# A change to a kernel

A Trainium2 kernel in raw Bass. Each change is traced through the code before it is run; then its result is given, and at the end why.

## The inputs

From the reference program:

~~~python
kernel_name = 'mk_prb_d2_jaxref_r4_6b225a'
~~~

The reference program's inputs, by name, type and shape:

~~~text
L0_attn_x: float32 [2, 2048, 256]
L0_attn_c_attn_w: float32 [256, 768]
L0_attn_c_attn_b: float32 [768]
L0_attn_c_proj_w: float32 [256, 256]
L0_attn_c_proj_b: float32 [256]
L0_ffn_ln_g: float32 [256]
L0_ffn_ln_b: float32 [256]
L0_ffn_abel_w: float32 [256, 256]
L0_ffn_abel_b: float32 [256]
L0_ffn_gate_w_moe: float32 [256, 8]
L0_ffn_gate_b_moe: float32 [8]
L0_ffn_w1: float32 [8, 256, 1024]
L0_ffn_b1: float32 [8, 1024]
L0_ffn_w2: float32 [8, 1024, 256]
L0_ffn_b2: float32 [8, 256]
L0_ffn_gens: float32 [3, 256, 256]
L0_ffn_mix_w: float32 [512, 1]
L0_ffn_mix_b: float32 [1]
L1_attn_in_proj_w: float32 [1024, 256]
L1_attn_conv_w: float32 [512, 1, 4]
L1_attn_conv_b: float32 [512]
L1_attn_x_proj_w: float32 [48, 512]
L1_attn_dt_proj_w: float32 [512, 16]
L1_attn_dt_proj_b: float32 [512]
L1_attn_A_log: float32 [512, 16]
L1_attn_D: float32 [512]
L1_attn_out_proj_w: float32 [256, 512]
L1_ffn_weight: float32 [256, 256]
L1_ffn_alpha: float32 [1]
L1_ffn_bias: float32 [256]
~~~

## The kernel

This version passes the check below. Parts that the changes do not touch are left out, as marked.

~~~python
from contextlib import ExitStack
import concourse.bass as bass
from concourse import mybir
F32 = mybir.dt.float32
BF16 = mybir.dt.bfloat16
I32 = mybir.dt.int32
ALU = mybir.AluOpType
ACT = mybir.ActivationFunctionType
AX = mybir.AxisListType
ds = bass.ds
P = 128
B, S, D = 2, 2048, 256
T = B * S
NT = T // P
KD = D // P
H, HS = 16, 16
SCALE = float(HS) ** -0.5
E, DF = 8, 4 * D
KF = DF // P
NROT = 3
EPS = 1e-5
CH = 512
TPC = CH // P
NC = T // CH
CPB = S // CH
QT = S // P
HG = 4
NG = B * H // HG
# ... lines 29 to 39 left out
NS = 16
RANK = D // 16
# ... lines 42 to 49 stand in the diff
SPLIT = 8
TWICE = 2
DEEP = 3
class Chain:
    def __init__(self, eng, sem):
        self.eng, self.sem, self.base, self.turn, self.n = eng, sem, 0, 0, 0
    def enter(self, turn):
        self.base, self.n, self.turn = self.base + self.n, 0, turn
    def leave(self, turns, per):
        assert self.n == per, (self.n, per)
        self.base, self.turn, self.n = self.base + turns * per, 0, 0
    def mark(self, ins):
        ins.then_inc(self.sem, 1)
        self.n += 1
        return self.base + self.turn + self.n
    def link(self, ins):
        self.eng.wait_ge(self.sem, self.mark(ins))
    def straight(self):
        self.base, self.n = self.base + self.n, 0
    def settle(self):
        self.eng.wait_ge(self.sem, self.base + self.turn + self.n)
# ... lines 71 to 82 left out
NM, NE = len(MU), len(EU)
STEPS = NE // HG
# ... lines 85 to 129 left out
    number, bank, before, last = {}, {}, {}, {}
    for i, (job, b) in enumerate(out):
        number[job], bank[job], before[job] = i, b, last.get(b, -1) + 1
        last[b] = i
    return number, bank, before
# ... lines 135 to 141 stand in the diff
        def sb(name, shape, dt=F32, at=ctx):
            return at.enter_context(nc.sbuf_tensor(name, shape, dt))
        def sem(name):
            return ctx.enter_context(nc.semaphore(name))
        def dram(name, shape, dt=F32):
            return nc.dram_tensor(name, shape, dt, kind="Internal").ap()
# ... lines 148 to 151 left out
        def rows(t):
            return t.rearrange("(t p) d -> p t d", p=P)
        def fat(t):
            return t.rearrange("(k p) n -> p k n", p=P)
        qk_d = dram("qk_parts", [3, 2, NG * GR, S], BF16)
        v_d = dram("v_rows", [T, D])
        xr_d = dram("residual_rows", [T, D])
        ab_d = dram("abel_rows", [T, D])
        at_d = dram("attn_rows", [T, D])
# ... lines 161 to 168 stand in the diff
        ones_r = sb("ones_r", [1, P])
        inw = sb("inw", [P, KD, 2 * INNER])
# ... lines 171 to 178 left out
        m0 = ExitStack()
# ... lines 180 to 182 left out
        lng = sb("lng", [P, 2, KD], at=m0)
        slot = sb("slot", [P, NT, TOPK], I32, at=m0)
        wt = sb("wt", [P, TOPK, NT], at=m0)
        eid = sb("eid", [P, NBLK], at=m0)
        eidi = sb("eidi", [P, NBLK], I32, at=m0)
        adot = sb("adot", [P, NT], at=m0)
        rwb = sb("rwb", [P, D], at=m0)
        rot = sb("rot", [P, KD, D], at=m0)
        tbb = sb("tbb", [P, 1, D], at=m0)
        alph = sb("alph", [P, 1], at=m0)
        tw = sb("tw", [P, KD, D], at=m0)
# ... lines 194 to 204 stand in the diff
        gb = sb("gb", [P, NROT, KD, D], at=m1)
        er = sb("er", [P, NROT, KD, D], at=m1)
# ... lines 207 to 209 left out
        nri = sb("nri", [P, 8], I32, at=m1)
        X1 = sb("X1", [P, NT // 2, D], at=m1)
# ... lines 212 to 233 left out
        X, XN = (X0, X1), (XN0, XN1)
# ... lines 235 to 238 left out
        onet = sb("onet", [P, NT], at=m1)
        run = sb("run", [P, E, NT], at=m1)
        blk = sb("blk", [P, NBLK], at=m1)
        blki = sb("blki", [P, NBLK], I32, at=m1)
        ex = sb("ex", [P, 6, E], at=m1)
        exi = sb("exi", [P, 2, E], I32, at=m1)
# ... lines 245 to 251 stand in the diff
        oT = sb("oT", [P, CH], at=m2)
        ao = sb("ao", [P, TPC, GR], at=m2)
# ... lines 254 to 281 stand in the diff
        inx = sb("inx", [P, DEEP, 3, TPC, D], at=m3)
        atT = sb("atT", [P, KD, CH], at=m3)
        mot = sb("mot", [P, 2, TPC, D], at=m3)
        moT = sb("moT", [P, KD, CH], at=m3)
        gz = sb("gz", [P, 2, TOPK, TPC], at=m3)
        ge = sb("ge", [P, 2, TPC], at=m3)
        gw = sb("gw", [P, 2, TOPK, TPC], at=m3)
# ... lines 289 to 347 left out
        s_full, s_free = sem("s_full"), sem("s_free")
        s_score, s_exp, s_pv, s_tri = sem("s_score"), sem("s_exp"), sem("s_pv"), sem("s_tri")
# ... lines 350 to 358 stand in the diff
        s_yg, s_ci = [sem(f"s_yg{i}") for i in range(DEEP)], [sem(f"s_ci{i}") for i in range(DEEP)]
        s_gz, s_ge, s_gw, s_mo0, s_mo, s_abg, s_base = (sem(n) for n in ("s_gz", "s_ge", "s_gw", "s_mo0", "s_mo", "s_abg", "s_base"))
# ... lines 361 to 373 left out
        def alone(eng):
            eng.sem_inc(s_alone, 1)
# ... lines 376 to 378 left out
        def _(sp):
            sp.dma_start(X0[:, :, :], x_t[:, 0:NT // 2, :]).then_inc(s_x[0], 16)
            sp.sem_inc(s_x2d, 16)
            sp.sem_inc(s_sent, 1)
            sp.sem_inc(s_qd, 64)
            sp.sem_inc(s_vd, 16)
            sp.sem_inc(s_ad, 16)
            sp.sem_inc(s_aod, 16)
            sp.dma_start(wqkv[:, :, :], fat(aw)).then_inc(s_w, 16)
# ... lines 388 to 418 left out
            def store_projected(b, c, n):
# ... lines 420 to 429 left out
                sp.dma_start(rows(xr_d)[:, ds(n * TPC, TPC), :], X[b][:, ds(c * TPC, TPC), :]).then_inc(s_xrd, 16)
# ... lines 431 to 450 left out
            def store_max(g, par, qc):
                sp.wait_ge(s_mr, g * CPB + (qc + 1))
                sp.dma_start(max_d[qc].rearrange("a (r q) -> r a q", q=P), n3[:, qc, :, :]).then_inc(s_md, 16)
                sp.wait_ge(s_md, (g * CPB + (qc + 1)) * 16)
                sp.dma_start(qs[par][ROWS:FULL, :, qc * CH:(qc + 1) * CH],
                             max_d[qc].rearrange("a (h n) -> a h n", h=HG)).then_inc(s_mrow[qc], 16)
            def load_rows(c):
# ... lines 458 to 464 stand in the diff
                    sp.wait_ge(s_vg, g + 1)
                    load_v(g + 1)
# ... lines 467 to 473 stand in the diff
                        store_max(g + 1, 1 - par, u[1])
                    if u[0] == "back":
                        sp.wait_ge(s_free, base + (r + 1))
# ... lines 477 to 480 left out
                if stack:
                    sp.wait_ge(s_pv, (g + 1) * STEPS + 2)
# ... lines 483 to 492 stand in the diff
            sp.dma_start(wpj[:, :, :], fat(pw)).then_inc(s_tw, 16)
            for dst, src in ((inw[:, :, :], fat(in_wt)), (cw[:, :, :], conv_w.rearrange("(k p) a t -> p k (a t)", p=P)), (cb[:, :], cols(conv_b)), (xpw[:, :, :], fat(xp_wt)), (dtw[2 * NS:, :], dt_wt),
                             (dtb[:, :], cols(dt_b)), (A[:, :, :], a_log.rearrange("(k p) n -> p k n", p=P)),
# ... lines 496 to 539 stand in the diff
                    sp.dma_start(inx[:, c % DEEP, k, :, :], src[:, c * TPC:(c + 1) * TPC, :]).then_inc(s_ci[c % DEEP], 16)
# ... lines 541 to 543 left out
            def store_rows(c):
                sp.wait_ge(s_res, c + 1)
                sp.dma_start(rows(x1_d)[:, c * TPC:(c + 1) * TPC, :], x1o[:, c % 2, :, :]).then_inc(s_co[c % 2], 16)
# ... lines 547 to 564 left out
            def finish(n):
                sp.dma_start(xo[:, :, :], rows(x1_d)[:, n * TPC:(n + 1) * TPC, :]).then_inc(s_xo, 16)
# ... lines 567 to 580 left out
        def _(pool):
            po = Chain(pool, c_pool)
# ... lines 583 to 591 left out
            for m in (idf, idb):
                pool.affine_select(out=m[:, :], in_=m[:, :], compare_op=ALU.not_equal, fill=1.0, base=0,
                                   pattern=[[-1, P]], channel_multiplier=1).then_inc(s_const, 1)
            pool.affine_select(out=mask_q[:, :], in_=mask_q[:, :], compare_op=ALU.is_ge, fill=MASKED, base=0,
                               pattern=[[-1, P]], channel_multiplier=1).then_inc(s_const, 1)
            for k in range(TAYLOR):
                pool.affine_select(out=kid[:, k, :, :], in_=kid[:, k, :, :], compare_op=ALU.not_equal,
                                   fill=float(k + 1), base=0, pattern=[[P, KD], [-1, D]],
                                   channel_multiplier=1).then_inc(s_const, 1)
            po.mark(pool.memset(onet[:, :], 1.0))
            po.link(pool.memset(tri[:, :], 1.0))
            po.mark(pool.affine_select(out=tri[:, :], in_=tri[:, :], compare_op=ALU.is_gt, fill=0.0, base=0,
                                       pattern=[[1, P]], channel_multiplier=-1))
            po.link(pool.iota(blki[:, :], pattern=[[1, NBLK]], base=0, channel_multiplier=0))
            pool.sem_inc(s_pos, 1)
            pool.wait_ge(s_w, 10 * 16)
            for n in range(NC):
                own = slice(n % CPB * TPC, (n % CPB + 1) * TPC)
                xr = X[n // CPB][:, own, :]
                pool.wait_ge(s_x2h, n + 1)
                po.link(pool.tensor_tensor(xr, xr, XN[n // CPB][:, own, :], ALU.add))
                pool.tensor_tensor(xr, xr, bpj[:, :, :].broadcast_to(BIG), ALU.add).then_inc(s_xr, 1)
                pool.wait_ge(s_ac, n + 2)
                pool.wait_ge(s_adot, n)
                pool.tensor_tensor(abm, ABc[:, :, :], mixw[:, 0:1, :].broadcast_to(BIG), ALU.mult).then_inc(s_abm, 1)
# ... lines 617 to 626 stand in the diff
            po.link(pool.memset(vg[:, :, :, :, HS:32], 0.0))
            po.link(pool.memset(vg[:, :, :, :, HS:HS + 1], 1.0))
            def spread(g, par):
                pool.wait_ge(s_vl, (g + 1) * 16)
                alone(pool)
                pool.tensor_copy(vg[:, par, :, :, 0:HS], vl[:, :, :].rearrange("p t (h d) -> p t h d", h=HG)).then_inc(s_vg, 1)
            def scatter(c):
# ... lines 634 to 641 left out
                pool.wait_ge(s_sct, (c + 1) * (16 * TPC * TOPK))
                pool.sem_inc(s_sent, 1)
            def triangles(g, qcs):
                for m, n in enumerate(DIAGONAL):
# ... lines 646 to 650 left out
                    t = Pt[:, n % PRING, q0:q0 + P]
# ... lines 652 to 658 stand in the diff
                    g = i * 2 + par
                    triangles(g, range(CPB - 1))
                    pool.wait_ge(s_pv, g * STEPS + 2)
# ... lines 662 to 665 left out
            triangles(NG - 2, range(CPB - 1))
            pool.wait_ge(s_pv, (NG - 2) * STEPS + 2)
            spread(NG - 1, 1)
            scatter(NG - 2)
            triangles(NG - 2, (CPB - 1,))
            triangles(NG - 1, range(CPB - 1))
# ... lines 672 to 683 stand in the diff
                    for k in range(TOPK):
                        i = c * TPC + t
                        pool.indirect_dma_start(yg[:, c % DEEP, t, k, :], None, ys_d[:, :],
                                                bass.IndirectOffsetOnAxis(ap=slot[:, i, k:k + 1], axis=0)).then_inc(s_yg[c % DEEP], 16)
            def base(c):
# ... lines 689 to 691 left out
            def biased(c):
# ... lines 693 to 695 left out
                pool.tensor_tensor(x1o[:, c % 2, :, :], x1c[:, :, :], tbb[:, :, :].broadcast_to(BIG), ALU.add).then_inc(s_x1b, 1)
# ... lines 697 to 717 left out
            for j in range(4):
                po.link(pool.affine_select(out=pick8[:, :, :], in_=pick8[:, :, :], compare_op=ALU.not_equal, fill=1.0,
                                           base=-32 * j, pattern=[[-8, 4], [-1, 8], [0, NS]], channel_multiplier=1))
            po.link(pool.affine_select(out=pickBC[:, :, :], in_=pickBC[:, :, :], compare_op=ALU.not_equal, fill=1.0,
                                       base=0, pattern=[[-NS, 2], [0, 8], [-1, NS]], channel_multiplier=1))
            po.link(pool.affine_select(out=fold[:, :, :], in_=fold[:, :, :], compare_op=ALU.is_ge, fill=0.0,
                                       base=0, pattern=[[P, 4], [-NS, 32]], channel_multiplier=1))
            po.link(pool.affine_select(out=fold[:, :, :], in_=fold[:, :, :], compare_op=ALU.is_ge, fill=0.0,
                                       base=NS - 1, pattern=[[-P, 4], [NS, 32]], channel_multiplier=-1))
# ... lines 727 to 787 left out
        def _(act):
# ... lines 789 to 804 left out
            def first_norm(n):
                act.wait_ge(s_var, 3 * (n // CPB) + 2)
                for t in range(TPC):
                    i = n * TPC + t
                    j = i % (NT // 2)
                    ins = act.activation(XN[n // CPB][:, j, :], X[n // CPB][:, j, :], ACT.Identity, bias=sm[:, 5, i:i + 1], scale=sm[:, 4, i:i + 1])
                ins.then_inc(s_xn, 1)
            def second_norm(n):
# ... lines 813 to 816 left out
                for t in range(TPC):
                    i = n * TPC + t
                    ins = act.activation(x2h[:, t, :], XN[n // CPB][:, i % (NT // 2), :], ACT.Copy, scale=sm[:, 10, i:i + 1])
# ... lines 820 to 849 left out
            def horner(k):
                for g in range(NROT):
                    act.wait_ge(s_hor, (TAYLOR - k) * NROT + g + 1)
                    act.activation(er[:, g, :, :], ps[:, 4 + g, :].rearrange("p (k n) -> p k n", k=KD), ACT.Copy,
                                   scale=1.0 / k).then_inc(s_hev, 1)
# ... lines 855 to 882 left out
            act.activation(rwb[:, :], ps[:, 5, 0:D], ACT.Copy).then_inc(s_rw, 1)
            act.sem_inc(s_exp, NE)
            act.sem_inc(s_oT, 1)
            def evict(g, qc, base, plan):
                act.wait_ge(s_pv, g * STEPS + (LAST_STEP[qc] + 1 + 2))
                before = [r for r, u in enumerate(ring_of(plan)) if u == ("back", qc - 1)]
                act.wait_ge(s_full, base + (before[0] + 1 if before else 0))
                act.activation(oT[:, :], ps[:, 7, :], ACT.Copy).then_inc(s_oT, 1)
            def exps(g, base, plan):
                for n, (h, qc, kt, q0) in enumerate(EU):
                    if n % HG == 0:
                        act.wait_ge(s_pv, g * STEPS + (n // HG + 1))
                    act.wait_ge(s_score, g * NE + (n + 1))
                    act.activation(Pt[:, n % PRING, q0:CH], ps[:, 4 + n % SRING, q0:CH], ACT.Exp, scale=SCALE).then_inc(s_exp, 1)
                    if n % HG == HG - 1 and n // HG - 1 in LAST_STEP:
                        evict(g, EU[n - HG][1], base, plan)
                evict(g, CPB - 1, base, plan)
            with act.Fori(0, NG - 1) as g:
# ... lines 901 to 930 stand in the diff
                act.activation(tq[:, k, :], tw[:, k, :], ACT.Abs, accum_out=tsum[:, k:k + 1]).then_inc(s_abs, 1)
            act.preload_act_table_set(LOGEXP)
            def gate_exp(c):
                act.wait_ge(s_gz, c + 1)
                act.activation(ge[:, c % 2, :], gz[:, c % 2, 0, :], ACT.Exp, scale=-1.0).then_inc(s_ge, 1)
            def weighted(c):
# ... lines 937 to 939 left out
                for t in range(TPC):
                    ins = act.activation(mot[:, c % 2, t, :], yg[:, c % DEEP, t, 0, 0:D], ACT.Copy, scale=gw[:, c % 2, 0, t:t + 1])
                ins.then_inc(s_mo0, 1)
                act.wait_ge(s_ci[c % DEEP], c // DEEP * 48 + 48)
                for t in range(TPC):
                    ab = inx[:, c % DEEP, 1, t, :]
                    ins = act.activation(ab, ab, ACT.Copy, scale=gm[:, c % 2, t:t + 1])
                ins.then_inc(s_abg, 1)
# ... lines 948 to 1095 left out
        def _(dve):
# ... lines 1097 to 1188 left out
            dve.tensor_reduce(sm[:, 1, :], tmp, AX.X, ALU.add).then_inc(s_top, 1)
# ... lines 1190 to 1196 left out
            before = ps[:, 0, 0:NT * E].rearrange("p (t e) -> p t e", e=E)
            total = ps[:, 1, 0:NT * E].rearrange("p (t e) -> p t e", e=E)
            dve.wait_ge(s_pos, 1)
# ... lines 1200 to 1211 stand in the diff
            for k, sk in enumerate((s0, s1)):
                dv.link(dve.tensor_tensor(tmp, sk, place, ALU.mult))
                dv.link(dve.tensor_reduce(sl[:, k, :], tmp, AX.X, ALU.add))
                dv.link(dve.tensor_copy(slot[:, :, k], sl[:, k, :]))
                dv.link(dve.tensor_copy(wt[:, k, :], sm[:, 4 + k, :]))
            dv.mark(dve.tensor_copy(blk[:, :], blki[:, :]))
# ... lines 1218 to 1224 left out
            def ring(gm, gx, base, plan):
                for r, u in enumerate(ring_of(plan)):
                    slot = ps[:, 2 * (r % 2):2 * (r % 2) + 2, :].rearrange("p a n -> p (a n)")
                    dve.wait_ge(s_full, base + (r + 1))
                    if u[0] == "max":
                        _, h, t, k0, n = u
                        qc = t // TPC
                        dve.tensor_reduce(mp[:, qc, h, t % TPC, k0 // 1024:k0 // 1024 + 1], slot[:, 0:n], AX.X, ALU.max).then_inc(s_free, 1)
                        if (h, t) == (HG - 1, TPC * (qc + 1) - 1) and k0 + n == P * (t + 1):
                            dve.wait_ge(s_free, base + (r + 1))
# ... lines 1235 to 1238 left out
                    elif u[0] == "turn":
# ... lines 1240 to 1244 left out
                        dve.tensor_tensor(nr[:, :], v, n3[:, qc, 0, :], ALU.subtract).then_inc(s_free, 1)
                        dve.wait_ge(s_free, base + (r + 1))
                        dv.link(dve.tensor_copy(n3[:, qc, 1, :], nr[:, :]))
                        dve.tensor_tensor(n3[:, qc, 2, :], nr[:, :], n3[:, qc, 1, :], ALU.subtract).then_inc(s_mr, 1)
                        dve.wait_ge(s_mr, gm * CPB + (qc + 1))
                    else:
                        qc = u[1]
                        v = slot[:, 0:CH].rearrange("p (t h c) -> p t h c", t=TPC, h=HG)
                        dv.link(dve.reciprocal(rec[:, :, :], v[:, :, :, HS]))
                        dve.wait_ge(s_aod, gx * (16 * CPB) + (qc + 1) * 16)
                        o = ao[:, :, :].rearrange("p t (h d) -> p t h d", h=HG)
# ... lines 1256 to 1278 stand in the diff
            for k in range(KD):
                dve.tensor_scalar(rwd[:, k, :], idf[:, :], rwc[:, k:k + 1], None, ALU.mult).then_inc(s_rw, 1)
            dv.straight()
            with dve.Fori(0, NG - 1) as g:
                dv.enter(g * 12)
                ring(g + 1, g, g * NR + NM, FULL_PLAN)
# ... lines 1285 to 1320 stand in the diff
            dve.tensor_tensor(tsum[:, 2:3], tsum[:, 0:1], tsum[:, 1:2], ALU.add).then_inc(s_tern, 1)
            dve.wait_ge(s_tern, 2)
            dv.link(dve.tensor_scalar(tsum[:, 3:4], ps[:, 3, 0:1], 0.7 / (D * D), None, ALU.mult))
            dv.link(dve.tensor_scalar(tsum[:, 4:5], tsum[:, 3:4], -1.0, None, ALU.mult))
            dv.mark(dve.tensor_scalar(tq[:, :, :], tw[:, :, :], tsum[:, 3:4], None, ALU.is_gt))
# ... lines 1326 to 1328 left out
            def gate_in(c):
                dve.wait_ge(s_yg[c % DEEP], (c // DEEP + 1) * (16 * TPC * TOPK))
# ... lines 1331 to 1335 left out
            def gate_out(c):
# ... lines 1337 to 1345 left out
                dve.sem_inc(s_gw, 1)
            def moe(c):
                dve.wait_ge(s_mo0, c + 1)
                for t in range(TPC):
                    m = mot[:, c % 2, t, :]
                    ins = dve.scalar_tensor_tensor(out=m, in0=yg[:, c % DEEP, t, 1, 0:D], scalar=gw[:, c % 2, 1, t:t + 1],
# ... lines 1352 to 1368 left out
            def normed(c):
# ... lines 1370 to 1376 left out
                for t in range(TPC):
                    ins = dve.tensor_scalar(x1n[:, t, :], x1c[:, t, :], x1v[:, t, 0:1], x1q[:, t:t + 1], ALU.subtract, ALU.mult)
# ... lines 1379 to 1469 left out
        def _(pe):
            def mm(o, lhsT, rhs, start=True, stop=True, **kw):
                return pe.matmul(o, lhsT, rhs, start=start, stop=stop, **kw)
# ... lines 1473 to 1595 left out
            def attention(g, gm, base, plan, par, loads, between=()):
                r, done = 0, 0
                for step, u in enumerate(plan):
# ... lines 1599 to 1630 left out
                    if not (isinstance(base, int) and base + r < 2):
                        pe.wait_ge(s_free, base + (r - 1))
# ... lines 1633 to 1659 left out
            for g in range(NG - 1):
# ... lines 1661 to 1725 stand in the diff
                if c:
                    pe.wait_ge(s_atT, c)
                for t in range(TPC):
                    for k in range(KD):
                        last = pe.transpose(ps[:, k, t * P:(t + 1) * P], inx[:, c % DEEP, 0, t, k * P:(k + 1) * P], idf[:, :])
# ... lines 1731 to 1846 left out
            def reduce(p):
# ... lines 1848 to 1852 left out
                for j in range(4):
                    last = mm(ps[32 * j:32 * j + 32, 6, :], fold[:, i, :], Ch[:, (2 * p + j // 2) % 6, j % 2, :], False, i == 3,
                              tile_position=(0, 32 * j))
# ... lines 1856 to 1919 left out
                    output(NC - 1, a, t)
# ... lines 1921 to 1927 stand in the diff
def kernel(**inputs):
    import numpy as _np
# ... lines 1930 to 1932 left out
    laid = dict(inputs)
    laid["gens_transposed"] = _np.asarray(inputs["L0_ffn_gens"]).transpose(0, 2, 1)
    for name, source in (("in_proj_transposed", "L1_attn_in_proj_w"), ("x_proj_transposed", "L1_attn_x_proj_w"),
# ... lines 1936 to 1941 stand in the diff
    for name in _ORDER:
        a = _np.ascontiguousarray(laid[name])
# ... lines 1944 to 1946 left out
    build(nc, *args)
    r = _run(nc, [arrays], core_ids=[0])
    return r.results[0]["out_0"]
~~~

## The check

Each version is built for the chip and then run in the instruction-level simulator with its race detector on. The run must end, and the outputs must be finite and agree with the reference within bounds. A version can fail by a data race, a semaphore race, a deadlock, NaN or inf, wrong values, a read of memory that it has not written, or a refusal by the build. The simulator fills memory that was never written with NaN and refuses most reads of bytes that still belong to an earlier tile.

## Change 1, to the kernel above

~~~diff
--- before.py
+++ after.py
@@ -42,8 +42,9 @@
 TAPS = 4
 NX = RANK + 2 * NS
 TOPK = 2
-NBLK = TOPK * NT + E
-USED = NBLK - 1
+NBLK = (TOPK * T + E * (CH - 1)) // CH
+WRING = 3
+EW = KD * DF + KF * D + KF + KD
 BIG = [P, TPC, D]
 NQ = NS // 4
 YW = D + 1
@@ -135,7 +136,7 @@
 JOB, BANK, BEFORE = job_table()
 HRING, ARING = 4, 3
 LOGEXP = "natural_log_exp_and_others"
-def build(nc, x, aw, ab, pw, pb, ln_g, ln_b, abel_w, abel_b, gate_w, gate_b, w1, b1, w2, b2, gens, gens_t,
+def build(nc, x, aw, ab, pw, pb, ln_g, ln_b, abel_w, abel_b, gate_w, gate_b, experts, gens, gens_t,
           mix_w, mix_b, in_wt, conv_w, conv_b, xp_wt, dt_wt, dt_b, a_log, dd, out_wt, tern_wt, alpha, tern_b, out):
     with ExitStack() as ctx:
         ctx.enter_context(nc.allow_non_contiguous_dma(reason="vectors of a few hundred elements"))
@@ -161,8 +162,8 @@
         max_d = dram("max_rows", [CPB, 3, HG * CH], BF16)
         x1_d = dram("x1_rows", [T, D])
         x2_d = dram("x2_rows", [T, D])
-        xs_d = dram("expert_in", [NBLK * P, D])
-        ys_d = dram("expert_out", [USED * P, YW])
+        xs_d = dram("expert_in", [NBLK * CH, D])
+        ys_d = dram("expert_out", [NBLK * CH, YW])
         x1T_d = dram("x1_columns", [P, KD, T])
         ps = ctx.enter_context(nc.psum_tensor("ps", [P, 8, 512], F32))
         idf = sb("idf", [P, P])
@@ -194,11 +195,6 @@
         mixb = sb("mixb", [P, 1], at=m0)
         mixw = sb("mixw", [P, 2, D], at=m0)
         wpj = sb("wpj", [P, KD, D], at=m0)
-        b3 = sb("b3", [P, DF // 2], BF16, at=m0)
-        pickb = sb("pickb", [P, NBLK], BF16, at=m0)
-        rid = sb("rid", [P, 4], I32, at=m0)
-        pcur = sb("pcur", [P, 2], BF16, at=m0)
-        rof = sb("rof", [P, 4], at=m0)
         m1 = ExitStack()
         ga = sb("ga", [P, NROT, KD, D], at=m1)
         gt = sb("gt", [P, NROT, KD, D], at=m1)
@@ -245,7 +241,8 @@
         sl = sb("sl", [P, TOPK, NT], at=m1)
         m1.close()
         mw = ExitStack()
-        W1 = sb("W1", [P, E, KD, DF], at=mw)
+        we = sb("we", [P, WRING, EW], at=mw)
+        xg = sb("xg", [P, 2, TPC, D], at=mw)
         m2 = ExitStack()
         x2g = sb("x2g", [P, TPC, D], at=m2)
         sidx = sb("sidx", [P, TPC, TOPK], I32, at=m2)
@@ -254,28 +251,28 @@
         rec = sb("rec", [P, TPC, HG], at=m2)
         mp = sb("mp", [P, CPB, HG, TPC, 2], at=m2)
         mn = sb("mn", [P, CPB, HG * TPC], at=m2)
-        sb("gap", [P, 56], at=m2)
+        n3 = sb("n3", [HG * TPC, CPB, 3, P], BF16, at=m2)
+        nr = sb("nr", [HG * TPC, P], at=m2)
+        zero = sb("zero", [P, 1, D], at=m2)
+        sb("gap", [P, 920], at=m2)
         qk0 = sb("qk0", [P, 2, HG, S], BF16, at=m2)
         qk1 = sb("qk1", [P, 2, HG, S], BF16, at=m2)
         vg = sb("vg", [P, 2, QT, HG, 32], at=m2)
         vl = sb("vl", [P, QT, GR], at=m2)
         Pt = sb("Pt", [P, PRING, CH], at=m2)
-        n3 = sb("n3", [HG * TPC, CPB, 3, P], BF16, at=m2)
-        nr = sb("nr", [HG * TPC, P], at=m2)
-        xg = sb("xg", [P, 2, D], at=m2)
-        zero = xg[:, 0:1, :]
-        bt, br = Pt[:, 0, :], Pt[:, 1, :]
         qs, ks = [[t[:, w, :, :] for t in (qk0, qk1)] for w in range(2)]
         m2.close()
         m4 = ExitStack()
-        W2 = sb("W2", [P, E, KF, D], at=m4)
-        b2b = sb("b2b", [P, E, D], at=m4)
-        xgT = sb("xgT", [P, 2, KD, P], at=m4)
-        hg = sb("hg", [P, 2, DF], at=m4)
-        hT = sb("hT", [P, 2, KF, P], at=m4)
-        yb = sb("yb", [P, 2, YW], at=m4)
-        yp = sb("yp", [P, D], at=m4)
+        sb("gap4", [P, 2048], at=m4)
+        xgT = sb("xgT", [P, KD, CH], at=m4)
+        hT = sb("hT", [P, KF, CH], at=m4)
+        yT = sb("yT", [P, KD, CH], at=m4)
+        yb = sb("yb", [P, 2, TPC, YW], at=m4)
+        yp = sb("yp", [P, 2, D], at=m4)
         m4.close()
+        w1 = we[:, :, 0:KD * DF].rearrange("p w (k f) -> p w k f", k=KD)
+        w2 = we[:, :, KD * DF:KD * DF + KF * D].rearrange("p w (k n) -> p w k n", k=KF)
+        b1, b2 = we[:, :, EW - KF - KD:EW - KD], we[:, :, EW - KD:EW]
         mw.close()
         m3 = ExitStack()
         yg = sb("yg", [P, DEEP, TPC, TOPK, YW], at=m3)
@@ -350,9 +347,8 @@
         s_md = sem("s_md")
         s_oT, s_aod = sem("s_oT"), sem("s_aod")
         s_mn, s_mr, s_mrow = sem("s_mn"), sem("s_mr"), [sem(f"s_mrow{i}") for i in range(CPB)]
-        s_ew, s_ew2, s_b = sem("s_ew"), sem("s_ew2"), sem("s_b")
+        s_we = [sem(f"s_we{i}") for i in range(WRING)]
         s_zero, s_zd, s_x2d, s_cnt, s_pos, s_x2g, s_sct, s_sent = (sem(n) for n in ("s_zero", "s_zd", "s_x2d", "s_cnt", "s_pos", "s_x2g", "s_sct", "s_sent"))
-        s_bz, s_pick = sem("s_bz"), sem("s_pick")
         s_xg, s_ys = [sem(f"s_xg{i}") for i in range(2)], [sem(f"s_ys{i}") for i in range(2)]
         s_tp, s_xgT, s_hid, s_gelu, s_turn, s_hT, s_dn, s_yr, s_yb = (sem(n) for n in ("s_tp", "s_xgT", "s_hid", "s_gelu", "s_turn", "s_hT", "s_dn", "s_yr", "s_yb"))
         s_tw, s_tout, s_res = sem("s_tw"), sem("s_tout"), sem("s_res")
@@ -458,7 +454,7 @@
                 sp.wait_ge(s_sent, c + 1)
                 sp.dma_start(x2g[:, :, :], rows(x2_d)[:, ds(c * TPC, TPC), :]).then_inc(s_x2g, 16)
             def load_block(i, par):
-                sp.dma_start(xg[:, par, :], xs_d[ds(i * P, P), :]).then_inc(s_xg[par], 16)
+                sp.dma_start(xg[:, par, :, :], rows(xs_d)[:, i * TPC:(i + 1) * TPC, :]).then_inc(s_xg[par], 16)
             def period(g, par, plan, base, more, stack):
                 load_rows(g)
                 if more:
@@ -467,7 +463,7 @@
                 steps = ring_of(plan)
                 for r, u in enumerate(steps):
                     if not more and r == len(steps) - 1:
-                        sp.wait_ge(s_sent, NG)
+                        sp.wait_ge(s_sent, NG + 1)
                         load_block(0, 0)
                         load_block(1, 1)
                     if u[0] == "turn":
@@ -483,10 +479,6 @@
                     load_rest(g + 2, par)
             load_group(1, 1)
             load_v(0)
-            sp.wait_ge(s_bz, 1)
-            for j in range(2):
-                for a in range(3):
-                    sp.dma_start(bt[32 * j + E * a:32 * j + E * a + E, :], b1[:, j * CH:(j + 1) * CH]).then_inc(s_b, 16)
             sp.dma_start(tw[:, :, :], fat(tern_wt)).then_inc(s_tw, 16)
             sp.dma_start(alph[:, :], row(alpha).broadcast_to([P, 1])).then_inc(s_tw, 16)
             sp.dma_start(tbb[:, 0, :], row(tern_b).broadcast_to([P, D])).then_inc(s_tw, 16)
@@ -496,44 +488,39 @@
                              (Dv[:, :], cols(dd)), (outw[:, :, :], fat(out_wt))):
                 sp.dma_start(dst, src).then_inc(s_lw, 16)
             sp.wait_ge(s_zero, 2)
-            for c in range(NBLK // 8):
-                sp.dma_start(rows(xs_d)[:, c * 8:(c + 1) * 8, :], zero[:, :, :].broadcast_to([P, 8, D])).then_inc(s_zd, 16)
+            for c in range(NBLK):
+                sp.dma_start(rows(xs_d)[:, c * TPC:(c + 1) * TPC, :], zero[:, :, :].broadcast_to(BIG)).then_inc(s_zd, 16)
             for qc in range(CPB):
                 store_max(0, 0, qc)
             sp.wait_ge(s_rw, KD + 2)
-            for e in range(E):
-                sp.dma_start(W1[:, e, :, :], w1[e, :, :].rearrange("(k p) f -> p k f", p=P)).then_inc(s_ew, 16)
+            def load_experts(i):
+                e = sp.value_load(eidi[0:1, i:i + 1], min_val=0, max_val=E - 1)
+                sp.dma_start(we[:, i % WRING, :], experts[ds(e, 1), :, :].rearrange("a p n -> (a p) n")).then_inc(s_we[i % WRING], 16)
+            for i in range(WRING):
+                load_experts(i)
             with sp.Fori(0, NG // 2 - 1) as i:
                 for par in range(2):
                     g = i * 2 + par
                     period(g, par, FULL_PLAN, g * NR + NM, True, True)
             period(NG - 2, 0, FULL_PLAN, NM + (NG - 2) * NR, True, False)
-            def load_w2(experts):
-                for e in experts:
-                    sp.dma_start(W2[:, e, :, :], w2[e, :, :].rearrange("(k p) f -> p k f", p=P)).then_inc(s_ew2, 16)
-            sp.wait_ge(s_pv, (NG - 1) * STEPS + 2)
-            load_w2(range(1, 5))
             period(NG - 1, 1, LAST_PLAN, NM + (NG - 1) * NR, False, False)
             stage_end(sp, 2)
             def store_block(i, par):
-                sp.wait_ge(s_yb, i + 2)
-                sp.dma_start(ys_d[ds(i * P, P), :], yb[:, par, :]).then_inc(s_ys[par], 16)
-            sp.sem_inc(s_ys[0], 16)
-            sp.sem_inc(s_ys[1], 16)
+                sp.wait_ge(s_yb, 2 * i + 2)
+                sp.dma_start(rows(ys_d)[:, i * TPC:(i + 1) * TPC, :], yb[:, par, :, :]).then_inc(s_ys[par], 16)
+            for i in range(NBLK):
+                if i + 2 < NBLK:
+                    sp.wait_ge(s_tp, 2 * i + 2)
+                    load_block(i + 2, i % 2)
+                if i and i + 2 < NBLK:
+                    sp.wait_ge(s_hT, 2 * i)
+                    load_experts(i + 2)
+                if i:
+                    store_block(i - 1, (i - 1) % 2)
+            store_block(NBLK - 1, (NBLK - 1) % 2)
             sp.wait_ge(s_aod, 16 * (NG * CPB + 1))
-            load_w2((0, 5, 6, 7))
-            sp.dma_start(b2b[:, :, :], b2.rearrange("(a e) n -> a e n", a=1).broadcast_to([P, E, D])).then_inc(s_b, 16)
-            sp.wait_ge(s_tp, 1)
-            load_block(2, 0)
-            with sp.Fori(0, NBLK // 2 - 2) as i:
-                for par in range(2):
-                    sp.wait_ge(s_tp, i * 2 + (par + 2))
-                    load_block(i * 2 + (par + 3), 1 - par)
-                    store_block(i * 2 + par, par)
-            for i in range(USED - 3, USED):
-                store_block(i, i % 2)
             for par in range(2):
-                sp.wait_ge(s_ys[par], 16 * ((USED + 1 - par) // 2 + 1))
+                sp.wait_ge(s_ys[par], 16 * ((NBLK + 1 - par) // 2))
             stage_end(sp, 3)
             def load_chunk(c):
                 for k, src in enumerate((rows(at_d), rows(ab_d), rows(xr_d))):
@@ -617,10 +604,6 @@
             stage_end(pool, 1)
             pool.memset(zero[:, :, :], 0.0).then_inc(s_zero, 1)
             pool.wait_ge(s_zero, 2)
-            pool.memset(bt, 0.0).then_inc(s_bz, 1)
-            pool.wait_ge(s_bz, 1)
-            po.link(pool.iota(rid[:, 0:1], pattern=[[0, 1]], base=0, channel_multiplier=1))
-            pool.sem_inc(s_bz, 1)
             for par in range(2):
                 pool.memset(ks[par][ROWS:FULL, :, :], 1.0).then_inc(s_stack, 1)
                 pool.wait_ge(s_stack, par + 1)
@@ -652,7 +635,7 @@
                     pool.affine_select(out=t, in_=t, compare_op=ALU.is_ge, fill=0.0, base=0,
                                        pattern=[[1, P]], channel_multiplier=-1).then_inc(s_tri, 1)
             spread(0, 0)
-            pool.wait_ge(s_zd, 16 * (NBLK // 8))
+            pool.wait_ge(s_zd, 16 * NBLK)
             with pool.Fori(0, NG // 2 - 1) as i:
                 po.enter(i * 2)
                 for par in range(2):
@@ -672,12 +655,6 @@
             scatter(NG - 1)
             triangles(NG - 1, (CPB - 1,))
             stage_end(pool, 2)
-            def expert_rows(i, par):
-                pool.wait_ge(s_hid, i + 1)
-                pool.tensor_copy(pcur[0:64, par:par + 1], pickb[0:64, ds(i, 1)]).then_inc(s_pick, 1)
-            with pool.Fori(0, NBLK // 2) as i:
-                for par in range(2):
-                    expert_rows(i * 2 + par, par)
             stage_end(pool, 3)
             def gather(c):
                 for t in range(TPC):
@@ -901,30 +878,21 @@
                 exps(g, g * NR + NM, FULL_PLAN)
             exps(NG - 1, NM + (NG - 1) * NR, LAST_PLAN)
             stage_end(act, 2)
-            act.sem_inc(s_xgT, 1)
-            act.sem_inc(s_gelu, 2)
-            def columns(i, par):
-                act.wait_ge(s_tp, i + 1)
-                act.wait_ge(s_hid, i + 1)
-                for k in range(KD):
-                    ins = act.activation(xgT[:, par, k, :], ps[:, 6, k * P:(k + 1) * P], ACT.Identity,
-                                         bias=lng[:, 1, k:k + 1], scale=lng[:, 0, k:k + 1])
-                ins.then_inc(s_xgT, 1)
-            def gelu(i, par):
-                act.wait_ge(s_hid, i + 3)
-                act.wait_ge(s_turn, i + 1)
-                act.activation(hg[:, par, :], ps[:, 2 * par:2 * par + 2, :].rearrange("p a n -> p (a n)"), ACT.Gelu).then_inc(s_gelu, 1)
-            columns(0, 0)
-            gelu(0, 0)
-            columns(1, 1)
-            with act.Fori(0, NBLK // 2 - 2) as i:
-                for par in (1, 0):
-                    j = i * 2 + (2 - par)
-                    gelu(j, par)
-                    columns(j + 1, 1 - par)
-            gelu(USED - 2, 1)
-            columns(USED - 1, 0)
-            gelu(USED - 1, 0)
+            def columns(i, k):
+                act.wait_ge(s_tp, 2 * i + k + 1)
+                act.activation(xgT[:, k, :], ps[:, 5 + k, :], ACT.Identity,
+                               bias=lng[:, 1, k:k + 1], scale=lng[:, 0, k:k + 1]).then_inc(s_xgT, 1)
+            def gelu(i, f):
+                act.wait_ge(s_hid, i * KF + f + 1)
+                act.activation(hT[:, f, :], ps[:, (i * KF + f) % 3, :], ACT.Gelu, bias=b1[:, i % WRING, f:f + 1]).then_inc(s_gelu, 1)
+            for k in range(KD):
+                columns(0, k)
+            for i in range(NBLK):
+                for f in range(KF):
+                    gelu(i, f)
+                if i + 1 < NBLK:
+                    for k in range(KD):
+                        columns(i + 1, k)
             stage_end(act, 3)
             act.wait_ge(s_tw, 4 * 16)
             for k in range(KD):
@@ -1200,12 +1168,12 @@
             for e in range(E):
                 dv.mark(dve.tensor_tensor_scan(run[:, e, :], onet[:, :], total[:, :, e], 0.0, ALU.mult, ALU.add))
             dv.settle()
-            dv.link(dve.tensor_scalar(exi[:, 0, :], run[:, :, NT - 1], float(P - 1), None, ALU.add))
-            dv.link(dve.tensor_single_scalar(exi[:, 1, :], exi[:, 0, :], P.bit_length() - 1, ALU.logical_shift_right))
+            dv.link(dve.tensor_scalar(exi[:, 0, :], run[:, :, NT - 1], float(CH - 1), None, ALU.add))
+            dv.link(dve.tensor_single_scalar(exi[:, 1, :], exi[:, 0, :], CH.bit_length() - 1, ALU.logical_shift_right))
             dv.link(dve.tensor_copy(ex[:, 0, :], exi[:, 1, :]))
             dv.link(dve.tensor_tensor_scan(ex[:, 1, :], onet[:, 0:E], ex[:, 0, :], 0.0, ALU.mult, ALU.add))
             dv.link(dve.tensor_tensor(ex[:, 2, :], ex[:, 1, :], ex[:, 0, :], ALU.subtract))
-            dv.link(dve.tensor_scalar(ex[:, 3, :], ex[:, 2, :], float(P), None, ALU.mult))
+            dv.link(dve.tensor_scalar(ex[:, 3, :], ex[:, 2, :], float(CH), None, ALU.mult))
             dv.link(dve.tensor_tensor(place, before, run[:, :, :].rearrange("p e t -> p t e"), ALU.add))
             dv.link(dve.tensor_tensor(place, place, total, ALU.subtract))
             dv.link(dve.tensor_tensor(place, place, ex[:, 3:4, :].broadcast_to([P, NT, E]), ALU.add))
@@ -1256,23 +1224,7 @@
                         r4 = rec[:, :, :].rearrange("p t (h a) -> p t h a", a=1).broadcast_to([P, TPC, HG, HS])
                         dve.tensor_tensor(o, v[:, :, :, 0:HS], r4, ALU.mult).then_inc(s_free, 1)
                         dve.wait_ge(s_free, base + (r + 1))
-            def expert_biases():
-                h = slice(0, 64)
-                dve.wait_ge(s_b, 6 * 16)
-                dve.wait_ge(s_bz, 2)
-                dv.mark(dve.tensor_single_scalar(rid[:, 1:2], rid[:, 0:1], E - 1, ALU.bitwise_and))
-                dv.link(dve.tensor_single_scalar(rid[:, 2:3], rid[:, 0:1], 31, ALU.bitwise_and))
-                dv.mark(dve.tensor_copy(rof[:, 0:1], rid[:, 1:2]))
-                dv.mark(dve.tensor_scalar(rof[:, 1:2], rid[:, 2:3], float(E), -1.0, ALU.is_ge, ALU.mult))
-                dv.link(dve.tensor_scalar(rof[:, 2:3], rid[:, 2:3], float(2 * E), -1.0, ALU.is_ge, ALU.mult))
-                dv.mark(dve.tensor_scalar(pickb[:, :], eid[:, :], rof[:, 0:1], None, ALU.is_equal))
-                for a in (1, 2):
-                    dv.link(dve.tensor_copy(b3[h, :], (bt, br)[a - 1][h, :]))
-                    dv.link(dve.scalar_tensor_tensor(out=br[h, :], in0=b3[h, :], scalar=rof[h, a:a + 1], in1=(bt, br)[a - 1][h, :],
-                                                     op0=ALU.mult, op1=ALU.add))
-                dve.tensor_copy(b3[h, :], br[h, :]).then_inc(s_pick, 1)
             ring(0, None, 0, FIRST_PLAN)
-            expert_biases()
             dve.wait_ge(s_fev, 2)
             dv.link(dve.tensor_tensor(rwp, rot[:, :, :], mixw[:, 1:2, :].broadcast_to([P, KD, D]), ALU.mult))
             dv.link(dve.tensor_reduce(rwc, rwp, AX.X, ALU.add))
@@ -1285,36 +1237,25 @@
                 dv.leave(NG - 1, 12)
             ring(None, NG - 1, NM + (NG - 1) * NR, LAST_PLAN)
             stage_end(dve, 2)
-            dve.sem_inc(s_hT, 1)
-            dve.sem_inc(s_yb, 1)
-            dve.sem_inc(s_yr, 1)
-            def turned(i, par):
-                dve.wait_ge(s_turn, i + 3)
+            def biased_columns(i):
                 dve.wait_ge(s_dn, i + 1)
-                dve.tensor_copy(hT[:, par, :, :], ps[:, 4:6, :].rearrange("p a (f t) -> p (a f) t", t=P)).then_inc(s_hT, 1)
-            def result(i, par):
-                dve.wait_ge(s_dn, i + 3)
-                dve.wait_ge(s_ys[par], i // 2 * 16 + 16)
-                e = dve.value_load(eidi[0:1, ds(i, 1)], min_val=0, max_val=E - 1)
-                y = yb[:, par, 0:D]
-                dve.tensor_tensor(y, ps[:, 7, 0:D], b2b[:, ds(e, 1), :].rearrange("p a n -> p (a n)"), ALU.add).then_inc(s_yr, 1)
-                dve.wait_ge(s_yr, i + 2)
-                dv.link(dve.tensor_tensor(yp[:, :], y, rwb[:, :], ALU.mult))
-                dve.tensor_reduce(yb[:, par, D:YW], yp[:, :], AX.X, ALU.add).then_inc(s_yb, 1)
-            turned(0, 0)
-            dve.wait_ge(s_b, 7 * 16)
+                for k in range(KD):
+                    dve.tensor_scalar(yT[:, k, :], ps[:, 3 + k, :], b2[:, i % WRING, k:k + 1], None, ALU.add).then_inc(s_hT, 1)
+            def result(i, h):
+                par, own = i % 2, slice(2 * h, 2 * h + 2)
+                dve.wait_ge(s_turn, 2 * i + h + 1)
+                if i > 1:
+                    dve.wait_ge(s_ys[par], 16 * (i // 2))
+                dve.tensor_copy(yb[:, par, own, 0:D], ps[:, 7, :].rearrange("p (t n) -> p t n", n=D)).then_inc(s_yr, 1)
+                dve.wait_ge(s_yr, 2 * i + h + 1)
+                dv.link(dve.tensor_tensor(yp[:, :, :], yb[:, par, own, 0:D],
+                                          rwb[:, :].rearrange("p (a n) -> p a n", a=1).broadcast_to([P, 2, D]), ALU.mult))
+                dve.tensor_reduce(yb[:, par, own, D], yp[:, :, :], AX.X, ALU.add).then_inc(s_yb, 1)
             dv.straight()
-            with dve.Fori(0, NBLK // 2 - 2) as i:
-                dv.enter(i * 2)
-                for par in (1, 0):
-                    j = i * 2 + (2 - par)
-                    result(j - 1, 1 - par)
-                    turned(j, par)
-                dv.leave(NBLK // 2 - 2, 2)
-            for j in range(USED - 2, USED):
-                result(j - 1, (j - 1) % 2)
-                turned(j, j % 2)
-            result(USED - 1, 0)
+            for i in range(NBLK):
+                biased_columns(i)
+                for h in range(2):
+                    result(i, h)
             stage_end(dve, 3)
             dv.straight()
             dve.wait_ge(s_abs, 2)
@@ -1661,65 +1602,53 @@
                 attention(g, g + 1, NM + g * NR, FULL_PLAN, g % 2, 192 * ((g + 1) // 2 + 1))
             attention(NG - 1, None, NM + (NG - 1) * NR, LAST_PLAN, 1, None)
             stage_end(pe, 2)
-            pe.sem_inc(s_hid, 2)
-            pe.sem_inc(s_turn, 2)
-            pe.sem_inc(s_dn, 2)
-            pe.wait_ge(s_ew, E * 16)
-            pe.wait_ge(s_pick, 1)
-            def expert_of(i):
-                return pe.value_load(eidi[0:1, ds(i, 1)], min_val=0, max_val=E - 1)
-            def rows_in(i, par):
-                pe.wait_ge(s_xg[par], i // 2 * 16 + 16)
-                pe.wait_ge(s_xgT, i + 1)
+            def rows_in(i, k):
+                pe.wait_ge(s_xg[i % 2], i // 2 * 16 + 16)
+                if i:
+                    pe.wait_ge(s_xgT, 2 * i)
+                for t in range(TPC):
+                    last = pe.transpose(ps[:, 5 + k, t * P:(t + 1) * P], xg[:, i % 2, t, k * P:(k + 1) * P], idf[:, :])
+                last.then_inc(s_tp, 1)
+            def hidden(i, f):
+                n = i * KF + f
+                if f == 0:
+                    pe.wait_ge(s_we[i % WRING], i // WRING * 16 + 16)
+                    pe.wait_ge(s_xgT, 2 * i + 2)
+                if n > 2:
+                    pe.wait_ge(s_gelu, n - 2)
                 for k in range(KD):
-                    last = pe.transpose(ps[:, 6, k * P:(k + 1) * P], xg[:, par, k * P:(k + 1) * P], idf[:, :])
-                last.then_inc(s_tp, 1)
-            def hidden(i, par):
-                e = expert_of(i)
-                pe.wait_ge(s_xgT, i + 2)
-                pe.wait_ge(s_gelu, i + 1)
-                pe.wait_ge(s_pick, i + 2)
-                for j in range(2):
-                    r = slice(32 * j, 32 * j + 3 * E)
-                    mm(ps[:, 2 * par + j, :], pcur[r, par:par + 1].broadcast_to([3 * E, P]), b3[r, :], True, False, tile_position=(32 * j, 0))
-                for j in range(2):
-                    o = ps[:, 2 * par + j, :]
+                    last = mm(ps[:, n % 3, :], w1[:, i % WRING, k, f * P:(f + 1) * P], xgT[:, k, :], k == 0, k == KD - 1)
+                last.then_inc(s_hid, 1)
+            def down(i, f):
+                if f == 0 and i:
+                    pe.wait_ge(s_hT, 2 * i)
+                pe.wait_ge(s_gelu, i * KF + f + 1)
+                for k in range(KD):
+                    last = mm(ps[:, 3 + k, :], w2[:, i % WRING, f, k * P:(k + 1) * P], hT[:, f, :], f == 0, f == KF - 1)
+                if f == KF - 1:
+                    last.then_inc(s_dn, 1)
+            def rows_out(i, h):
+                pe.wait_ge(s_hT, 2 * i + 2)
+                if 2 * i + h:
+                    pe.wait_ge(s_yr, 2 * i + h)
+                for t in range(2):
                     for k in range(KD):
-                        last = mm(o, xgT[:, par, k, :], W1[:, ds(e, 1), k, j * 512:(j + 1) * 512], False, k == KD - 1)
-                last.then_inc(s_hid, 1)
-            def turn(i, par):
-                pe.wait_ge(s_gelu, i + 3)
-                pe.wait_ge(s_hT, i + 1)
+                        last = pe.transpose(ps[:, 7, t * D + k * P:t * D + (k + 1) * P],
+                                            yT[:, k, (2 * h + t) * P:(2 * h + t + 1) * P], idf[:, :])
+                last.then_inc(s_turn, 1)
+            for k in range(KD):
+                rows_in(0, k)
+            for i in range(NBLK):
                 for f in range(KF):
-                    last = pe.transpose(ps[:, 4 + f // 4, f % 4 * P:(f % 4 + 1) * P], hg[:, par, f * P:(f + 1) * P], idf[:, :])
-                last.then_inc(s_turn, 1)
-            def down(i, par):
-                e = expert_of(i)
-                pe.wait_ge(s_hT, i + 2)
-                pe.wait_ge(s_yr, i + 1)
+                    hidden(i, f)
+                    if i and f in (3, 6):
+                        rows_out(i - 1, f // 6)
                 for f in range(KF):
-                    last = mm(ps[:, 7, 0:D], hT[:, par, f, :], W2[:, ds(e, 1), f, :], f == 0, f == KF - 1)
-                last.then_inc(s_dn, 1)
-            rows_in(0, 0)
-            hidden(0, 0)
-            rows_in(1, 1)
-            turn(0, 0)
-            with pe.Fori(0, NBLK // 2 - 2) as i:
-                for par in (1, 0):
-                    j = i * 2 + (2 - par)
-                    hidden(j, par)
-                    rows_in(j + 1, 1 - par)
-                    pe.wait_ge(s_ew2, E * 16)
-                    down(j - 1, 1 - par)
-                    turn(j, par)
-            hidden(USED - 2, 1)
-            rows_in(USED - 1, 0)
-            down(USED - 3, 0)
-            turn(USED - 2, 1)
-            hidden(USED - 1, 0)
-            down(USED - 2, 1)
-            turn(USED - 1, 0)
-            down(USED - 1, 0)
+                    down(i, f)
+                    if i + 1 < NBLK and f in (1, 3):
+                        rows_in(i + 1, f // 3)
+            for h in range(2):
+                rows_out(NBLK - 1, h)
             stage_end(pe, 3)
             def front(c):
                 pe.wait_ge(s_ci[c % DEEP], c // DEEP * 48 + 48)
@@ -1921,7 +1850,7 @@
             stage_end(pe, 5)
 _ORDER = ["L0_attn_x", "L0_attn_c_attn_w", "L0_attn_c_attn_b", "L0_attn_c_proj_w", "L0_attn_c_proj_b",
           "L0_ffn_ln_g", "L0_ffn_ln_b", "L0_ffn_abel_w", "L0_ffn_abel_b", "L0_ffn_gate_w_moe", "L0_ffn_gate_b_moe",
-          "L0_ffn_w1", "L0_ffn_b1", "L0_ffn_w2", "L0_ffn_b2", "L0_ffn_gens", "gens_transposed",
+          "experts", "L0_ffn_gens", "gens_transposed",
           "L0_ffn_mix_w", "L0_ffn_mix_b", "in_proj_transposed", "L1_attn_conv_w", "L1_attn_conv_b",
           "x_proj_transposed", "dt_proj_transposed", "L1_attn_dt_proj_b", "L1_attn_A_log", "L1_attn_D",
           "out_proj_transposed", "ternary_transposed", "L1_ffn_alpha", "L1_ffn_bias"]
@@ -1936,6 +1865,9 @@
                          ("dt_proj_transposed", "L1_attn_dt_proj_w"), ("out_proj_transposed", "L1_attn_out_proj_w"),
                          ("ternary_transposed", "L1_ffn_weight")):
         laid[name] = _np.asarray(inputs[source]).T
+    by_tile = [_np.asarray(inputs[f"L0_ffn_{n}"]).reshape(E, a, P, -1).transpose(0, 2, 1, 3).reshape(E, P, -1)
+               for n, a in (("w1", KD), ("w2", KF), ("b1", KF), ("b2", KD))]
+    laid["experts"] = _np.concatenate(by_tile, axis=2)
     laid["x_proj_transposed"] = _np.roll(laid["x_proj_transposed"], -RANK, axis=1)
     nc = _bacc.Bacc("TRN2", target_bir_lowering=False, num_devices=1)
     arrays, args = {}, []
~~~

### Trace

1. Hunks in order.
- NBLK becomes (8192 + 8·511)//512 = 23; WRING = 3; EW = 2048 + 2048 + 8 + 2 = 4106; USED goes.
- `build` takes `experts` in place of w1, b1, w2, b2.
- xs_d and ys_d become 23·512 rows.
- m0 loses b3, pickb, rid, pcur, rof.
- mw holds `we` and `xg`; m2 moves n3, nr, zero before a new gap; m4 is rebuilt.
- Semaphores s_ew, s_ew2, s_b, s_bz, s_pick go; three s_we come.
- SP: four-tile `load_block`, s_sent threshold NG+1, zeroing loop, `load_experts`, a new stage 3.
- Pool: bias preparation and `expert_rows` go.
- ACT, DVE, PE: stage 3 is rewritten over banks 0-2, 3-4, 5-6, 7; routing rounds to 512.
- Host packs `experts`.

2. Are 23 blocks enough? The sum of ceil(n_e/512) with sum n_e = 8192 is at most floor(12280/512) = 23. The rounding adds 511 and shifts by `CH.bit_length() - 1` = 9, and offsets multiply by 512. Slots stay below 11776. The expert id beyond the last used block depends on left-out lines; the old table of 72 blocks had spare blocks too and its loops loaded ids for them under `max_val=E - 1`. The printed part is consistent.

3. Layout. `we` is 3·4106·4 = 49272 B, xg 8192 B. Does qk0 move relative to the base of m1? Old: 65536 + common + 224 = common + 65760. New: 49272 + 8192 + 3072 + 512 + 1024 + 3680 = 65752, or 65760 if `we` rounds up to 32 B. So qk0 keeps its place, to within 8 bytes at worst. The expert load occupies the first 49272 B, inside the region W1 took after the same `sp.wait_ge(s_rw, KD + 2)`. The zero write follows `stage_end(pool, 1)`; the barrier's body and the DVE stage boundary are left out, so this overlap is an open risk rather than a finding.

4. m4 against m2: x2g 4096, sidx 32, oT 2048, ao 1024 end at 7200, and `gap4` covers 8192. The last ao store may still be in flight after stage 2; nothing in stage 3 writes there, and the final `sp.wait_ge(s_aod, 16 * (NG * CPB + 1))` collects it. The old W2 and b2b waits left together with their buffers. Total space falls: m0 shrinks and m2 loses the old 2048 B xg.

5. Zeroing: 23 DMAs of four row tiles, `zero` broadcast to [P,4,D]; pool waits 16·23, the full total. `zero` is its own buffer, written by the memset before s_zero reaches 2. Closed.

6. Can the threshold NG+1 = 9 hang SP? s_sent starts with 1 and each of eight scatters adds 1, so 9 means scatter(7) is done. SP stops before the last ring step. Pool reaches scatter(7) after `triangles(NG - 1, range(CPB - 1))`, which concerns only qc 0..2. Those need the earlier "back" steps, whose stores SP has already issued. load_rows(7) was issued at the period's start. No cycle, and all of xs_d is now written before block 0 is read.

7. `load_experts(i)` reads eidi on SP in stage 2. Its DVE write precedes the rwd increments, which are part of s_rw; SP waits for KD+2. The source becomes [128, 4106], matching `we[:, i % WRING, :]`.
Ring reuse: at i = 1, `wait_ge(s_hT, 2)` precedes loading block 3 into slot 0. s_hT = 2 means both `biased_columns(0)` operations finished, hence down(0), gelu(0) and hidden(0) too. At i = 20, s_hT ≥ 40 means block 19 is done, and block 22 goes to slot 1 = 19 % 3. PE waits i//3·16+16 on that slot's own semaphore; ACT and DVE inherit it through s_hid and s_dn.

8. xg: block i+2 is loaded after s_tp ≥ 2i+2, both transposes of block i. rows_in(i) waits i//2·16+16. For i = 22: 192 = 12 loads on parity 0. Fits.

9. PE/ACT. rows_in(i,k) writes bank 5+k after s_xgT ≥ 2i, when columns(i-1) is done. columns(i+1) overwrites xgT after s_tp from a transpose issued behind hidden(i,7); the Trainium skill's TensorE page states that matmuls complete in program order, so the readers are finished. hidden n uses bank n%3 after s_gelu ≥ n-2, that is after job n-3. gelu(i,f) overwrites hT[f] after s_hid of a matmul behind down(i-1,7). down(i,f) waits i·8+f+1. All eight gelu operations precede columns(i+1), while rows_in(i+1,0) follows down(i,1), whose own wait asks for gelu(i,1). No cycle.

10. Accumulation: banks 3 and 4 each hold one group, opened at f == 0 and closed at f == 7. They are interleaved but in different banks, which the skill's PSUM page permits, since a first matmul clears one bank only. Each output is 512 fp32. Restart waits s_hT ≥ 2i.

11. DVE. biased_columns(i) writes yT after s_dn = i+1; rows_out(i-1,0/1) were issued at f = 3 and 6 of hidden(i), before down(i,7). rows_out(i,h) waits s_hT 2i+2 and s_yr 2i+h, so bank 7 has been copied. result waits s_turn 2i+h+1. For i = 22, s_ys[0] ≥ 176 = stores 0,2,…,20. The yp rewrite follows the wait on the later copy's s_yr; the queue is FIFO, so the previous reduce has finished. Reduce output [P,2] and the rwb broadcast [P,2,256] fit. SP stores after s_yb ≥ 2i+2; final waits are 12 and 11 stores.

12. Cross-engine progress: SP trip i needs rows_in(i) (PE trip i-1), down(i-1), and result(i-1) in PE trip i. PE trip i+1 needs load_block(i+2) from SP trip i, whose wait is already met. The removed initial increments match thresholds that now start at zero. Pool has nothing in stage 3 and removes no increment any printed wait needs.

13. Operands. PSUM reads are one tensor each; the bias pointers b1 and b2 are [P,1] fp32. Packing: w1 to [E,P,KD·DF], w2 to [E,P,KF·D], b1 and b2 to [E,P,KF] and [E,P,KD], in the order of the slices. w2 as stationary operand gives the output transposed, and rows_out turns it back: column t·256+k·128. Values agree.

14. Weighing: no printed place fails. The riskiest new access is the expert-ring refill, closed by `sp.wait_ge(s_hT, 2 * i)`; the remaining doubt is the lowered m2 buffers over m1 and unseen clamping of the block ids. The forecast is a pass.

Verdict before the run: it passes the check (chance of passing: 81 in 100).

### Result

The version passed the check. It also gave the right result on a Trainium2 chip.

## Why change 1 passed

A near version failed with a data race:

~~~text
RaceCondition: Single-core race (core 0)
READ(expert_in) without proper synchronization with prior op WRITE(expert_in) that updates s_sct to 912, but this READ only waited on s_sct >= 896. Both are SDMA packets (numbered per (queue, engine) ring, over the whole run, in the order their producers registered them): prior is packet #56 on SWDGE queue 0 (qPoolDynamic) engine 0; current is packets on HWDGE queue of SP (qSPDynamicHW) engines 0,1,2,3,4,5,6,7,8,9,10,11,12,13,14,15 (#427 on engine 0): different DMA queues, and nothing but a waited semaphore orders packets across queues. Remedy: wait the earlier DMA's semaphore before issuing t [cut]
[cut]
~~~

From that version to this one:

~~~diff
--- before.py
+++ after.py
@@ -464,5 +464,5 @@
                 for r, u in enumerate(steps):
                     if not more and r == len(steps) - 1:
-                        sp.wait_ge(s_sent, NG)
+                        sp.wait_ge(s_sent, NG + 1)
                         load_block(0, 0)
                         load_block(1, 1)
~~~

The easiest place to break is the first read of `xs_d`, because the change makes each block four times larger. `load_block(0, 0)` and `load_block(1, 1)` now read rows 0 to 1023, where 256 rows were read before.

`s_sent` starts at 1 and gains one after each of eight scatters. Each scatter first waits for `16 * TPC * TOPK` = 128 more on `s_sct`. The near version's `sp.wait_ge(s_sent, NG)` asks for 8, which is seven scatters, or 896. The message names that 896 and a write taking `s_sct` to 912, which is 896 + 16: a DMA of the eighth scatter.

`NG + 1` asks for 9, hence 1024, the full total. The message supplies the rule that only a waited semaphore orders packets across queues. The DMA page likewise accepts only the full completion count.

The kernel before the change also waited for `NG`. What likely protected it is that its 256 rows held only early entries of the first experts, scattered before the last chunk. The routing values are not printed, so this stays an inference. With 8192 entries over 8 experts, 1024 rows can reach entries from the last chunk.

The trace in hindsight. The forecast was right. Step 6 decided it: it counted the initial 1 plus eight scatters to 9, and checked that waiting there cannot block `scatter(NG - 1)`. It asked about a hang first and named the ordering only as its result; step 14 then ranked the expert-ring refill as riskiest, although the near version broke at the `s_sent` wait.



Steps 2 and 3 rested partly on left-out lines: the expert ids of spare blocks, the `stage_end` body and the lowered m2 buffers. The pass settles these for the tested input in the simulator, and the chip run gave the right result. The recounted values 23, 49272, 65752, 192 and 176 hold.

To carry over. When a change enlarges a DRAM block that is read while scatters into that tensor are still being issued, recount the wait before the first read, including any initial increment, until it covers the last scatter that can write those rows.
